# A change to a kernel

A Trainium2 kernel in raw Bass. Each change is traced through the code before it is run; then its result is given, and at the end why.

## The inputs

From the reference program:

~~~python
kernel_name = 'mk_gnn_preln_d2_gnn_r8_b52c8a'
~~~

The reference program's inputs, by name, type and shape:

~~~text
x: float32 [6250, 128]
src: int32 [106250]
dst: int32 [106250]
edge_attr_128: float32 [106250, 128]
edge_weight: float32 [106250]
L0_gnn_W_msg: float32 [384, 128]
L0_gnn_W_self: float32 [128, 128]
L1_gnn_W1_l: float32 [128, 128]
L1_gnn_b1_l: float32 [128]
L1_gnn_W1_r: float32 [128, 128]
L1_gnn_W2_l: float32 [128, 128]
L1_gnn_b2_l: float32 [128]
L1_gnn_W2_r: float32 [128, 128]
~~~

## The kernel

This version passes the check below. Parts that the changes do not touch are left out, as marked.

~~~python
from contextlib import ExitStack
import concourse.bass as bass
from concourse import mybir
P = 128
NODES, EDGES, FEATS = 6250, 106250, 128
BLOCKS = -(-NODES // P)
USED = BLOCKS * P
TILES = 13
CHUNK = P * TILES
CHUNKS = -(-EDGES // CHUNK)
LINE = CHUNKS * TILES
ACC = (BLOCKS + 1) * P
PAD_NODE = ACC - 1
EPS = 1e-5
UNROLL = 7
STEPS = BLOCKS // UNROLL
PARTS = ((0, 4), (4, 3))
# ... lines 18 to 21 left out
NCHUNK = GROUPS * GROUP
# ... lines 23 to 26 left out
COUNTED = 63
# ... lines 28 to 31 left out
SEGMENTS = ((0, 2), (2, 4), (4, 6), (6, 7))
# ... lines 33 to 38 left out
DENSE, DSUPER, PIECE = 12, 4, 4
DNODES = DSUPER * NCHUNK
DSUPERS = DENSE // DSUPER
PIECES = -(-BLOCKS // PIECE)
# ... lines 43 to 63 left out
def slots_of(i):
# ... lines 65 to 70 left out
    first = [f for f in tiles if f not in late]
# ... lines 72 to 78 left out
OWN_PARTS = ((0, 2), (2, 7))
# ... lines 80 to 82 left out
LATE = STEPS - 2
# ... lines 84 to 89 left out
def gnn_program(nc, x, src, dst, dst_lines, src_lines, factor_lines, edges, weights, biases, out):
# ... lines 91 to 104 left out
    node_rows = scratch("node_rows", (2, COUNTED * NCHUNK))
# ... lines 106 to 111 left out
    with ctx:
        def sb(name, shape, dt=f32):
            return ctx.enter_context(nc.sbuf_tensor(name, shape, dt))
        def ps(name, width=512):
# ... lines 116 to 123 left out
        REGION = GATHERED + 2 * STAGED
        home = sb("home", [P, 2 * USED + REGION])
        h_all, hT, region = home[:, 0:USED], home[:, USED:2 * USED], home[:, 2 * USED:2 * USED + REGION]
        h_sb = h_all.rearrange("p (t f) -> p t f", f=FEATS)
        halves = h_all.bitcast(f16).rearrange("p (t h f) -> p t h f", t=BLOCKS, h=2)
        sums_all = region[:, 0:ACCS].rearrange("p (n c) -> p n c", n=3)
        accA, accE, accN = (region[:, n * ACC:(n + 1) * ACC] for n in range(3))
        z_sb = accA[:, 0:USED].rearrange("p (t f) -> p t f", f=FEATS)
# ... lines 132 to 142 left out
        def carve(home, taken, width, dt=f32, partitions=P):
# ... lines 144 to 152 left out
        rest_sb = carve(high_home, late_high, UNROLL * FEATS).rearrange("p (t f) -> p t f", f=FEATS)
# ... lines 154 to 158 left out
        record_sb = carve(accN, in_accN, RECORD * LINE).rearrange("p (q r) -> p q r", r=RECORD)
        junk = [carve(accN, in_accN, LINE) for _ in range(2)]
        iota_i = carve(accN, in_accN, GCOLS + 1, i32)
        iota_step_i = carve(accN, in_accN, P, i32)
        point_first_i = carve(accN, in_accN, POINTS, i32)
        part_i32 = carve(accN, in_accN, 1, i32)
        point_first, line_lo, in_line, line_no, node_f, node_neg = (carve(accN, in_accN, POINTS) for _ in range(6))
        base_f, top_f = carve(accN, in_accN, CHUNKS, f32, 1), carve(accN, in_accN, CHUNKS, f32, 1)
        span_i = carve(accN, in_accN, CHUNKS, i32, 1)
        first_f = carve(accN, in_accN, POINTS + 1)
        group_size = carve(accN, in_accN, POINTS)
# ... lines 170 to 172 left out
        next_pick = [carve(accN, in_accN, P) for _ in range(2)]
# ... lines 174 to 176 left out
        ghot_all = carve(hT, in_hT, GROUPS * GW // 2, f16)
        own_hot = carve(hT, in_hT, NCHUNK // 2, f16)
        own_weight = carve(hT, in_hT, NCHUNK)
        node_sb = [carve(hT, in_hT, 2 * NCHUNK, f32, 1) for b in range(2)]
        sums_sb = carve(hT, in_hT, 2 * P)
        third_at = USED + in_hT[0]
        rows.append(carve(hT, in_hT, ROWS).rearrange("p (j f) -> p j f", j=TILES))
        rows_at = (2 * USED + ACCS, 2 * USED + ACCS + ROWS, third_at)
# ... lines 185 to 187 left out
        own_sb = carve(h_all, in_h, 2 * FEATS)
        piece_w = [carve(accN, in_N, PIECE * DNODES).rearrange("p (h a d) -> p h a d", h=2 * DSUPER, a=PIECE) for _ in range(2)]
        piece_h = [carve(accN, in_N, PIECE * FEATS).rearrange("p (a f) -> p a f", a=PIECE) for _ in range(2)]
        whot_all = [carve(accN, in_N, 4 * P, f16).rearrange("p (k n f) -> p k n f", k=4, n=2) for _ in range(2)]
        w_parts = [carve(accN, in_N, 2 * P).rearrange("p (n k) -> p n k", n=2) for _ in range(DTILES)]
        w_half = carve(accN, in_N, P // 2, f16)
        own_h = [carve(accN, in_N, FEATS) for _ in range(2)]
        own_hT = carve(accN, in_N, P)
        node_weight_rows = accN[0:BLOCKS, USED:USED + P]
# ... lines 197 to 205 left out
        node_weight = sb("node_weight", [P, BLOCKS])
# ... lines 207 to 209 left out
        w_sb = sb("w_sb", [P, 8, FEATS])
        bias_sb = sb("bias_sb", [P, 2, FEATS])
        iota_h = sb("iota_h", [P, GCOLS + 1], f16)
        ident = sb("ident", [P, P])
# ... lines 214 to 236 left out
        mark = sb("mark", [1, 2])
        table_mark = sb("table_mark", [1, len(SEGMENTS)])
        pool_turn = sb("pool_turn", [P, 1])
        psAE, psNS = ps("psAE", 1024), ps("psNS", 1024)
        psA, psE, psN = psAE[:, 0:512], psAE[:, 512:1024], psNS[:, 0:512]
# ... lines 242 to 245 left out
        turn_bank = [psN[:, :], psS[:, :]]
# ... lines 247 to 250 left out
        POOLED = PARTS[1][1]
# ... lines 252 to 279 left out
        piece_done, dense_read = sem("piece_done"), sem("dense_read")
        own_back = [sem(f"own_back{n}") for n in range(2)]
        weight_in, weight_turned, weight_kept = sem("weight_in"), sem("weight_turned"), sem("weight_kept")
        own_scaled = sem("own_scaled")
# ... lines 284 to 286 left out
        RUNS = ("main", "general")
# ... lines 288 to 295 left out
        added = [sem(f"added_{r}") for r in RUNS]
# ... lines 297 to 302 left out
        h_turned = [sem(f"h_turned{p}") for p in range(3)]
        hT_ready = [sem(f"hT_ready{p}") for p in range(3)]
# ... lines 305 to 310 left out
        node_out = [sem(f"node_out{b}") for b in range(2)]
        deg_in, inv_made, inv_out = sem("deg_in"), sem("inv_made"), sem("inv_out")
        counts_out = [sem(f"counts_out{h}") for h in range(2)]
        PASSES = (1, 2)
        ADDED = CHUNKS + 1 + DSUPERS
        halves_hi = [None] + [sem(f"halves_hi{p}") for p in PASSES]
        halves_lo = [None] + [sem(f"halves_lo{p}") for p in PASSES]
        ring_in = [None] + [[sem(f"ring_in{p}{r}") for r in range(2)] for p in PASSES]
        inv_in = [None] + [[sem(f"inv_in{p}{r}") for r in range(2)] for p in PASSES]
        rested = [None] + [sem(f"rested{p}") for p in PASSES]
        rest_kept = [None] + [sem(f"rest_kept{p}") for p in PASSES]
        super_done = [None] + [sem(f"super_done{p}") for p in PASSES]
        super_read = [None] + [sem(f"super_read{p}") for p in PASSES]
# ... lines 324 to 350 left out
        def pairs(engine, step):
            step(0, True, False)
            with engine.Fori(1, CHUNKS // 2 - 1) as i:
# ... lines 354 to 356 left out
        def _(sp):
# ... lines 358 to 384 left out
            def load_piece(g, n):
                at, b = g * PIECES + n, (g * PIECES + n) % 2
                lo, hi = n * PIECE, min(BLOCKS, (n + 1) * PIECE)
# ... lines 388 to 392 left out
                if at >= 2:
                    sp.wait_ge(piece_done, at - 1)
                sp.dma_start(piece_w[b][:, :, 0:hi - lo, :].rearrange("p h a d -> p h (a d)"),
                             weighted[g * 2 * DSUPER:(g + 1) * 2 * DSUPER, :, lo * HNODES:hi * HNODES].rearrange("h p n -> p h n")).then_inc(piece_in[b], 16)
                sp.dma_start(piece_h[b][:, 0:hi - lo, :], table_v[0][:, lo:hi, :]).then_inc(piece_in[b], 16)
            for i, c in enumerate(ORDER):
# ... lines 399 to 410 left out
                if c < COUNTED:
                    sp.wait_ge(kept, slot_end(i, "X"))
                    sp.dma_start(node_rows[:, c * NCHUNK:(c + 1) * NCHUNK].rearrange("(a r) n -> a r n", a=1),
                                 node_sb[b].rearrange("a (r n) -> a r n", r=2)).then_inc(node_out[b], 16)
                    t = i - OWN_MADE
                    if 0 <= t < BLOCKS:
                        sp.dma_start(own_rows[:, t * FEATS:(t + 1) * FEATS], own_sb[:, 0:FEATS]).then_inc(own_out, 16)
                    if i < BLOCKS:
                        if i == 0:
                            sp.wait_ge(fast_ready, 1)
                        sp.dma_start(own_h[b], table_v[0][:, i, :]).then_inc(own_in[b], 16)
                    for h in range(2):
                        sp.wait_ge(kept, slot_end(i, "C", (2, 4)[h]))
# ... lines 424 to 440 stand in the diff
                def load_counts(p, k):
                    sp.dma_start(ring[k % 2].rearrange("p (c n) -> p c n", c=SUPER),
                                 counts[k * SUPER:(k + 1) * SUPER, :, :].rearrange("c p n -> p c n")).then_inc(ring_in[p][k % 2], 16)
                def load_inverse(p, k):
                    sp.dma_start(inv_deg[k % 2], inv_row[k * SNODES:(k + 1) * SNODES].rearrange("(a n) -> a n", a=1)
                                 .to_broadcast([P, SNODES])).then_inc(inv_in[p][k % 2], 16)
                sp.wait_ge(added[0], ADDED)
# ... lines 448 to 451 left out
                for p in PASSES:
# ... lines 453 to 457 left out
                    else:
                        sp.wait_ge(super_done[1], SUPERS - 1)
                        load_counts(2, 0)
                        sp.wait_ge(super_read[1], SUPERS + 1)
                        load_inverse(2, 0)
                        sp.wait_ge(super_done[1], SUPERS)
                        load_counts(2, 1)
                        sp.wait_ge(super_read[1], SUPERS + 2)
                        load_inverse(2, 1)
                    for k in range(2, SUPERS):
                        sp.wait_ge(super_done[p], k - 1)
                        load_counts(p, k)
# ... lines 470 to 475 stand in the diff
                    sp.wait_ge(w_out[h], 16 * DENSE)
                sp.wait_ge(own_out, 16 * BLOCKS)
                sp.wait_ge(added[0], ADDED)
                sp.dma_start(h_sb, table_v[0]).then_inc(h_back, 16)
                for p in range(3):
                    if p == 0:
                        sp.wait_ge(added[0], ADDED)
# ... lines 483 to 490 left out
                    if p:
                        sp.wait_ge(h_ready[p], BLOCKS)
                        sp.dma_start(table_v[p], z_sb).then_inc(table_out[p], 16)
                    with sp.Fori(0, CHUNKS // 2 - 1) as i:
# ... lines 495 to 499 left out
            with sp.Fori(0, STEPS) as i:
                sp.wait_ge(out_ready, i * UNROLL + UNROLL)
                sp.dma_start(out.rearrange("p (t f) -> p t f", f=FEATS)[:, bass.ds(i * UNROLL, UNROLL), :],
                             z_sb[:, bass.ds(i * UNROLL, UNROLL), :]).then_inc(out_done, 16)
            sp.wait_ge(out_done, 16 * STEPS)
        @block.gpsimd
        def _(pool):
# ... lines 507 to 519 left out
            pool.affine_select(out=ident[:, :], in_=ones[:, :], compare_op=ALU.is_equal, fill=0.0,
# ... lines 521 to 526 left out
            for s in range(STEPS):
                pool.wait_ge(norm_ready[0], s + 1)
                lo, hi = s * UNROLL + PARTS[1][0], (s + 1) * UNROLL
                for t in range(lo, hi):
                    pool.tensor_scalar(h_sb[:, t, :], x_sb[:, t, :], rstd[:, t:t + 1], shift[:, t:t + 1], ALU.mult, ALU.add).then_inc(h_scaled, 1)
                pool.wait_ge(h_scaled, (s + 1) * POOLED)
                pool.tensor_scalar(h_sb[:, lo:hi, :], h_sb[:, lo:hi, :], 0.0, None, ALU.max).then_inc(h_pooled, 1)
# ... lines 534 to 565 left out
            def gather(p, tables_out, from_table):
                pool.wait_ge(*tables_out)
                pool.memset(pool_turn[:, :], 0.0).then_inc(turns, 1)
                def step(i, first):
                    for b in range(2):
                        pool.wait_ge(turns, i * 2 + (p * (CHUNKS + 1) + b + 1))
                        pool.wait_ge(src_in[1][b], i * 16 + (p * CHUNKS // 2 + 1) * 16)
                        if not first:
                            pool.wait_ge(rows_used[1], i * 2 + (p * CHUNKS + b - 1))
                        pool.tensor_tensor(pool_turn[:, :], eps_col[:, :], eps_col[:, :], ALU.add).then_inc(turns, 1)
                        rows_of(1, b, b, from_table)
                step(0, True)
                with pool.Fori(1, CHUNKS // 2) as i:
                    step(i, False)
                pool.wait_ge(turns, (p + 1) * (CHUNKS + 1))
# ... lines 581 to 587 stand in the diff
                    pool.memset(acc, 0.0).then_inc(acc_zero[1], 1)
                gather(0, (acc_zero[1], 3), table[0])
                for p in (1, 2):
                    pool.wait_ge(mixed[p - 1], BLOCKS)
                    pool.wait_ge(table_out[p], 16)
                    pool.wait_ge(h_turned[p], BLOCKS)
                    if p == 1:
                        pool.wait_ge(halves_lo[1], STEPS)
                    pool.memset(accA[:, :], 0.0).then_inc(acc_zero[1], 1)
                    if p == 1:
                        pool.memset(accN, 0.0).then_inc(acc_zero[1], 1)
                    gather(p, (table_out[p], 16), table[p])
        @block.scalar
        def _(act):
# ... lines 602 to 604 left out
            def deviations(p, i):
                act.wait_ge(var_ready[p], i * UNROLL + UNROLL)
                at = bass.ds(i * UNROLL, UNROLL)
                nc.scalar.activation(std[:, at], meanvar[:, at, 1], ACT.Sqrt, bias=eps_col[:, 0:1]).then_inc(std_ready[p], 1)
            def normal_rows(p, i, to):
                act.wait_ge(norm_ready[p], i + 1)
                for k in range(UNROLL - POOLED if p == 0 else UNROLL):
                    t = i * UNROLL + k
                    nc.scalar.activation(row(to, t), row(x_sb, t), ACT.Relu, bias=shift[:, bass.ds(t, 1)],
                                         scale=rstd[:, bass.ds(t, 1)]).then_inc(h_ready[p], 1)
            def high_half(p, i):
                at = bass.ds(i * UNROLL, UNROLL)
                act.wait_ge(h_ready[p], i * UNROLL + UNROLL)
                nc.scalar.activation(halves[:, at, 0, :], z_sb[:, at, :], ACT.Copy,
                                     scale=SCALE_1 if p == 1 else scaled[:, 0:1]).then_inc(halves_hi[p], 1)
            for s in range(STEPS + 1):
                if s < STEPS:
                    deviations(0, s)
                if s:
                    normal_rows(0, s - 1, h_sb)
            act.wait_ge(line_in, 32)
            nc.scalar.activation(record_sb[:, :, 1], line_now, ACT.Copy, scale=float(KEYS)).then_inc(record_made, 1)
            act.wait_ge(factor_in, 16)
            nc.scalar.activation(record_sb[:, :, 3], factor_line, ACT.Copy).then_inc(record_made, 1)
            act.wait_ge(parts_i, 3)
            nc.scalar.activation(record_sb[:, :, 2], work_b, ACT.Copy).then_inc(record_made, 1)
            act.wait_ge(picks_base, 1)
            for t in range(1, POINTS, 2):
# ... lines 633 to 635 left out
                nc.scalar.activation(junk[1], psL[t % 4][:, 0:LINE], ACT.Sign, bias=node_neg[:, t:t + 1], scale=-1.0,
                                     accum_out=in_line[:, t:t + 1])
                nc.scalar.activation(line_no[:, t:t + 1], psL[t % 4][:, LINE:LINE + 1], ACT.Copy).then_inc(line_read[1], 1)
# ... lines 639 to 642 left out
            nc.scalar.activation(accE, eps_col[:, 0:1].to_broadcast([P, ACC]), ACT.Copy, scale=0.0).then_inc(acc_zero[0], 1)
            def keep_sums(i, s):
# ... lines 645 to 647 left out
                nc.scalar.activation(sums_sb, psA[:, 0:2 * P], ACT.Copy).then_inc(sums_kept, 1)
            def keep_tile(i, q):
# ... lines 650 to 655 left out
                nc.scalar.activation(tile_of(t).rearrange("p r k -> p (r k)"), banks_of(i, "T", q)[1], ACT.Copy).then_inc(kept, 1)
            def keep_counts(i, k):
                act.wait_ge(made, slot_end(i, "C", k))
                for u in range(2):
# ... lines 660 to 662 left out
                    done = nc.scalar.activation(staged[h][:, :, at:at + 2 * GROUP], banks_of(i, "C", k)[u][:, 0:BCOLS].rearrange("p (d a) -> p a d", a=KEYS),
                                                ACT.Copy)
                done.then_inc(kept, 1)
            def keep_own(i):
                act.wait_ge(made, slot_end(i, "X"))
                one, other = banks_of(i, "X")
                if i >= 2:
                    act.wait_ge(node_out[i % 2], i // 2 * 16)
                done = nc.scalar.activation(node_sb[i % 2], one[0:1, 0:2 * NCHUNK], ACT.Copy)
                t = i - OWN_MADE
                if 0 <= t < BLOCKS:
# ... lines 674 to 676 left out
                    done = nc.scalar.activation(own_sb, one[:, 2 * P:4 * P], ACT.Copy)
                if 0 <= i - OWN_AT < BLOCKS:
                    done = nc.scalar.activation(own_hT, other[:, 0:P], ACT.Copy)
                done.then_inc(kept, 1)
            def weigh_hots(i, k):
# ... lines 682 to 685 left out
                for j in range(4):
                    t, at = divmod(c * GROUPS + 4 * k + j, P)
                    done = nc.scalar.activation(whot_all[k % 2][:, j, 0, :], ghot(4 * k + j)[1], ACT.Copy, scale=w_parts[t][:, 0, at:at + 1])
                done.then_inc(whot_ready, 1)
            def keep_weighted(i, k):
                act.wait_ge(made, slot_end(i, "W", k))
                for u in range(2):
# ... lines 693 to 695 left out
                    done = nc.scalar.activation(weighted_sb[h][:, :, at:at + 2 * GROUP], banks_of(i, "W", k)[u][:, 0:BCOLS].rearrange("p (d a) -> p a d", a=KEYS),
                                                ACT.Copy)
                done.then_inc(kept, 1)
            for i, c in enumerate(ORDER):
                if c >= DENSE:
                    keep_sums(i, c - DENSE)
                for at, kind, n in slots_of(i):
# ... lines 703 to 707 left out
                        keep_own(i)
                        if c < DENSE:
                            weigh_hots(i, 0)
                    else:
                        keep_weighted(at, n)
                        if n + 2 < 5:
# ... lines 714 to 736 stand in the diff
                    act.wait_ge(mix_read[1], t + width)
                    z = z_sb[:, bass.ds(t, width), :]
                    nc.scalar.activation(z, z, ACT.Relu).then_inc(h_ready[2], width)
            with act.If(fast):
                act.wait_ge(top_v, 6 + len(SEGMENTS))
                with act.Fori(0, STEPS) as i:
                    high_half(2, i)
            for n, (lo, hi) in enumerate(SEGMENTS):
                act.wait_ge(soft_max, n + 1)
                with act.Fori(lo, hi) as i:
                    for k in range(UNROLL):
                        t = i * UNROLL + k
                        nc.scalar.activation(hT[:, bass.ds(t * P, P)], row(z_sb, t), ACT.Exp,
                                             bias=shift[:, bass.ds(t, 1)], accum_out=rstd[:, bass.ds(t, 1)]).then_inc(soft_exp, 1)
                act.wait_ge(soft_exp, hi * UNROLL)
                nc.scalar.activation(std[:, lo * UNROLL:hi * UNROLL], rstd[:, lo * UNROLL:hi * UNROLL], ACT.Ln).then_inc(soft_ln, 1)
# ... lines 753 to 755 left out
        def _(pe):
            pe.wait_ge(consts, 12)
            pe.wait_ge(span_v, 2)
            nc.tensor.transpose(psS[0:1, 0:P], line_min[:, :], ident[:, :]).then_inc(span_t, 1)
            nc.tensor.transpose(psS[0:1, P:2 * P], line_max[:, :], ident[:, :]).then_inc(span_t, 1)
            def turn(p, lo, hi):
                for s in range(lo, hi):
                    for q, (at, width) in enumerate(PARTS):
                        first = s * UNROLL + at
                        if p == 0:
                            pe.wait_ge(h_back, 16)
                        else:
                            pe.wait_ge(h_ready[p], first + width)
                        if s:
                            pe.wait_ge(hT_ready[p], first + width - UNROLL)
                        for n in range(width):
                            last = nc.tensor.transpose(turn_bank[q][:, n * P:(n + 1) * P], (h_sb if p == 0 else z_sb)[:, first + n, :], ident[:, :])
                        last.then_inc(h_turned[p], width)
            TERMS = {0: ((accA, W_J), (accE, W_E)),
                     1: ((hT, W1_R), (accA, W1_L)), 2: ((hT, W2_R), (accA, W2_L))}
            def products(s, q, terms, bank):
                at, width = PARTS[q]
                for n in range(width):
                    columns = slice((s * UNROLL + at + n) * P, (s * UNROLL + at + n + 1) * P)
                    for k, (frm, w) in enumerate(terms):
                        last = nc.tensor.matmul(bank[:, n * FEATS:(n + 1) * FEATS], frm[:, columns], w_sb[:, w, :],
                                                start=(k == 0), stop=(k == len(terms) - 1))
                return last
            def mix(p, s):
                for q, (at, width) in enumerate(PARTS):
# ... lines 786 to 790 left out
            for t in range(POINTS):
# ... lines 792 to 797 left out
                for lo, hi in ((0, 512), (512, LINE + 1)):
                    for n in range(2):
                        last = nc.tensor.matmul(psL[t % 4][:, lo:hi], row_pick[:, t, :], dst_parts[n][:, lo:hi],
# ... lines 801 to 804 left out
            for n in range(2):
                last = nc.tensor.matmul(psE[:, 0:POINTS], next_pick[n], first_f[:, n:n + POINTS], start=(n == 0), stop=(n == 1))
# ... lines 807 to 810 left out
            for n in range(4):
                nc.tensor.transpose(psE[0:1, n * P:(n + 1) * P], test_cols[:, n:n + 1], ident[:, :]).then_inc(test_t, 1)
# ... lines 813 to 821 left out
            def node_sums(i):
# ... lines 823 to 831 left out
                if 0 <= t < BLOCKS:
                    pe.wait_ge(own_in[t % 2], (t // 2 + 1) * 16)
                    done = nc.tensor.transpose(other[:, 0:P], own_h[t % 2], ident[:, :])
                done.then_inc(made, 1)
            def both_of(s, b, j):
                at = rows_at[s % ROW_SETS] + j * FEATS
                apart = 2 * USED + edges_at + b * EDGE_WORDS - rows_at[s % ROW_SETS]
                one = home[:, at:at + FEATS]
                return bass.AP(one.tensor, one.offset, [one.ap[0], [apart, 2], one.ap[1]])
            def turn_sums(s):
                pe.wait_ge(sums_kept, s + 1)
                for n in range(2):
                    last = nc.tensor.transpose(psA[:, SUMS_AT + n * P:SUMS_AT + (n + 1) * P], sums_sb[:, n * P:(n + 1) * P], ident[:, :])
                last.then_inc(sums_turned, 1)
            def turn_tile(i, q):
                bank = slot(i, "T", q)[1]
                pe.wait_ge(tile_rel, q + 1)
                for r in range(RECORD):
                    last = nc.tensor.transpose(bank[:, r * P:(r + 1) * P], tile_words[:, :, r], ident[:, :])
                last.then_inc(made, 1)
            def sum_chunk(i):
                b, s = i % 2, ORDER[i] - DENSE
                pe.wait_ge(meta_in[0][b], (i // 2 + 1) * 16)
                if i:
                    pe.wait_ge(added[0], ADDS[i - 1])
                if s >= 0:
                    pe.wait_ge(rows_in[0][s % ROW_SETS], (s // ROW_SETS + 1) * (16 * TILES))
                for part, (lo, hi) in enumerate(HOT_PARTS):
                    pe.wait_ge(hot_ready[0], 2 * i + part + 1)
                    for j in range(lo, hi):
# ... lines 862 to 883 left out
            def dense_piece(g, n):
                at, b = g * PIECES + n, (g * PIECES + n) % 2
# ... lines 886 to 888 left out
                if n == 0 and g:
                    pe.wait_ge(dense_read, g)
                for a in range(n * PIECE, min(BLOCKS, (n + 1) * PIECE)):
                    done = nc.tensor.matmul(psE[:, 0:DNODES].rearrange("p (h d) -> p h d", h=2 * DSUPER), piece_h[b][:, a - n * PIECE, :],
                                            piece_w[b][:, :, a - n * PIECE, :], start=(a == 0), stop=(a == BLOCKS - 1))
                done.then_inc(piece_done, 1)
            for i, c in enumerate(ORDER):
# ... lines 896 to 900 left out
                for n_th, (at, kind, n) in enumerate(slots_of(i)):
# ... lines 902 to 916 left out
            fast = pe.value_load(fast_row[0:1, 0:1], min_val=0, max_val=1)
            def mix_first(terms):
                for s in range(STEPS + 2):
                    if s < STEPS:
                        for q, (at, width) in enumerate(PARTS):
# ... lines 922 to 924 left out
                    if 2 <= s < LATE + 2:
                        turn(1, s - 2, s - 1)
                pe.wait_ge(mix_read[0], BLOCKS)
            def sum_super(p, k):
                r = k % 2
                pe.wait_ge(ring_in[p][r], (k // 2 + 1) * 16)
                pe.wait_ge(super_read[p], k + 1)
                tiles = ring[r].rearrange("p (c a d) -> p c a d", c=SUPER, a=KEYS)
                for a in range(BLOCKS):
                    if a % UNROLL == 0 and k == 0:
                        pe.wait_ge(halves_lo[p], a // UNROLL + 1)
                    for n in range(2):
                        last = nc.tensor.matmul((psA, psE)[r][:, 0:SNODES].rearrange("p (c d) -> p c d", c=SUPER), halves[:, a, n, :], tiles[:, :, a, :],
# ... lines 938 to 946 stand in the diff
                        sum_super(p, k)
                        if k == 0:
                            if p == 1:
                                turn(1, LATE, STEPS)
                            else:
                                turn(2, STEPS - 1, STEPS)
                            pe.wait_ge(hT_ready[p], BLOCKS)
                        if k in MIX_AT:
                            pe.wait_ge(super_read[p], -(-(MIX_AT[k] + 1) * UNROLL * P // SNODES) + 2)
# ... lines 956 to 963 left out
                    pe.wait_ge(super_read[p], SUPERS + 2)
                    for q, (at, width) in enumerate(PARTS):
                        pe.wait_ge(mix_read[p], (STEPS - 2) * UNROLL + at + width)
                        products(STEPS - 1, q, TERMS[p][1:], psB[q]).then_inc(mixed[p], width)
                    if p == 1:
                        pe.wait_ge(mix_read[1], BLOCKS)
                        pe.wait_ge(top_v, 1 + len(SEGMENTS))
                        nc.tensor.transpose(psB[0][0:1, 0:P], top_col[:, :], ident[:, :]).then_inc(top_t, 1)
# ... lines 972 to 974 left out
            with pe.Else():
# ... lines 976 to 982 left out
                def segment_sums(p):
                    def step(i, first, last):
                        for b in range(2):
# ... lines 986 to 993 left out
                                pe.wait_ge(hot_ready[1], count)
                                return sum_window(p, b)
                            with pe.If(more):
                                with pe.Fori(0, more) as w:
                                    window().then_inc(win_done[1], 1)
                            window().then_inc(win_done[1], 1)
# ... lines 1000 to 1005 stand in the diff
                mix_first(TERMS[0] + ((accN, W_I),))
                turn(1, LATE, STEPS)
                pe.wait_ge(hT_ready[1], BLOCKS)
                for p in (1, 2):
                    segment_sums(p)
                    pe.wait_ge(sums_ready[p], 1)
                    for s in range(STEPS):
                        mix(p, s)
                    if p == 1:
                        turn(2, 0, STEPS)
                        pe.wait_ge(mix_read[1], BLOCKS)
                        pe.wait_ge(hT_ready[2], BLOCKS)
        @block.vector
        def _(dve):
# ... lines 1020 to 1032 left out
            def scales_of(p, s):
# ... lines 1034 to 1036 left out
                nc.vector.scalar_tensor_tensor(out=shift[:, at], in0=meanvar[:, at, 0], scalar=-1.0, in1=rstd[:, at],
                                               op0=ALU.mult, op1=ALU.mult).then_inc(norm_ready[p], 1)
            nc.vector.memset(prev_line[0:1, :], 0).then_inc(v_self, 1)
            chain[0] += 1
            def mask_sources():
                dve.wait_ge(bound_in, 16)
                settle(nc.vector.tensor_scalar(bound_row[:, :], bound_dst[:, :], float(DENSE * NCHUNK), float(NODES), ALU.is_lt, ALU.mult))
# ... lines 1044 to 1064 left out
            settle(nc.vector.tensor_scalar(line_lo[:, :], point_first[:, :], line_first[:, 0:1], -1.0, ALU.subtract, ALU.mult))
# ... lines 1066 to 1073 left out
            settle(nc.vector.tensor_scalar(first_key[:, :], node_f[:, :], float(KEYS), None, ALU.mult))
# ... lines 1075 to 1088 left out
            nc.vector.scalar_tensor_tensor(out=record_sb[:, :, 0], in0=line_now, scalar=float(KEYS), in1=work_a,
                                           op0=ALU.mult, op1=ALU.add).then_inc(record_made, 1)
# ... lines 1091 to 1099 left out
            settle(nc.vector.tensor_scalar(in_line[:, 1:POINTS:2], in_line[:, 1:POINTS:2], float(LINE), 0.5, ALU.add, ALU.mult))
            settle(nc.vector.scalar_tensor_tensor(out=in_line[:, :], in0=line_no[:, :], scalar=float(LINE), in1=in_line[:, :],
                                                  op0=ALU.mult, op1=ALU.add))
# ... lines 1103 to 1109 left out
            def judge():
                dve.wait_ge(next_t, 1)
                settle(nc.vector.tensor_tensor(group_size[:, :], psE[:, 0:POINTS], first_f[:, 0:POINTS], ALU.subtract))
# ... lines 1113 to 1115 left out
                settle(nc.vector.tensor_scalar(tests[0:1, 6:7], base_f[0:1, DENSE + 1:DENSE + 2], -1.0, None, ALU.mult))
                dve.wait_ge(test_t, 4)
                for n in range(4):
                    settle(nc.vector.tensor_reduce(tests[0:1, n:n + 1], psE[0:1, n * P:(n + 1) * P], AX.X, ALU.max))
                settle(nc.vector.tensor_tensor(tests[0:1, 2:3], tests[0:1, 2:3], tests[0:1, 3:4], ALU.max))
                settle(nc.vector.tensor_scalar(tests[0:1, 3:4], tests[0:1, 2:3], -1.0, None, ALU.mult))
                for n, most in enumerate((float(P), 0.0, 2.0 ** 15, -2.0 ** -3, 0.0, float(DENSE * NCHUNK - 1), float(-DENSE * NCHUNK))):
                    settle(nc.vector.tensor_scalar(tests[0:1, n:n + 1], tests[0:1, n:n + 1], most, None, ALU.is_le))
                nc.vector.tensor_reduce(fast_row[:, :], tests[0:1, :], AX.X, ALU.min).then_inc(fast_ready, 1)
            def add_own(i):
                t = i - OWN_ADDED
                if 0 <= t < BLOCKS:
                    dve.wait_ge(kept, slot_end(i - 1, "X"))
                    nc.vector.tensor_tensor(x_sb[:, t, :], x_sb[:, t, :], own_sb[:, FEATS:2 * FEATS], ALU.add).then_inc(own_added, 1)
            def keep_turned(p, lo, hi):
                for i in range(lo, hi):
                    for q, (at, width) in enumerate(PARTS):
                        dve.wait_ge(h_turned[p], i * UNROLL + (at + width))
                        nc.vector.tensor_copy(hT[:, (i * UNROLL + at) * P:(i * UNROLL + at + width) * P],
                                              turn_bank[q][:, 0:width * P]).then_inc(hT_ready[p], width)
# ... lines 1136 to 1146 left out
            def build_hots(g, b, weighted=True):
                for j in range(TILES):
                    last = nc.vector.tensor_scalar(onehot[:, j, :], iota_h[:, 0:P], dst_rel[b][:, j:j + 1],
                                                   factor[b][:, j:j + 1] if weighted else None, ALU.is_equal,
                                                   *([ALU.mult] if weighted else []))
# ... lines 1152 to 1161 left out
            def node_weights(i, c):
                dve.wait_ge(own_ready, i * OWN + 1)
                for t, at, k, n in tile_parts(c):
                    hot, weight = (o[:, k * GROUP:(k + n) * GROUP].rearrange("p (k n) -> p k n", n=GROUP) for o in (own_hot, own_weight))
                    last = nc.vector.tensor_tensor(weight, hot, tile_of(t)[:, 3, at:at + n].unsqueeze(2).to_broadcast([P, n, GROUP]), ALU.mult)
# ... lines 1167 to 1177 left out
            def count_groups(i, c):
# ... lines 1179 to 1183 left out
                for half, ks in enumerate((range(SPLIT), range(SPLIT, GROUPS))):
# ... lines 1185 to 1198 left out
            nc.vector.memset(mark[:, :], 0.0).then_inc(added[0], 1)
# ... lines 1200 to 1206 left out
            def add_sums(i, c, base):
# ... lines 1208 to 1213 left out
                dve.wait_ge(added[0], adds[0])
                adds[0] += 1
                if c >= DENSE:
                    to = sums_all[:, 0:2, bass.ds(base, P)]
                    nc.vector.tensor_tensor(to, to, psA[:, SUMS_AT:SUMS_AT + 2 * P].rearrange("p (n f) -> p n f", n=2), ALU.add).then_inc(added[0], 1)
                else:
                    to = accE[:, bass.ds(base, P)]
                    nc.vector.tensor_tensor(to, to, psA[:, 0:P], ALU.add).then_inc(added[0], 1)
            def low_hots(i, ks):
                c = ORDER[i]
                for k in ks:
                    if c * 5 + k >= 2:
                        dve.wait_ge(made, slot_end(i, "W", k - 2) if k >= 2 else slot_end(WHEN[c - 1], "W", k + 3))
                    for j in range(4):
                        t, at = divmod(c * GROUPS + 4 * k + j, P)
                        last = nc.vector.tensor_scalar(whot_all[k % 2][:, j, 1, :], iota_h[:, 0:P], tile_of(t)[:, 2, at:at + 1],
                                                       w_parts[t][:, 1, at:at + 1], ALU.is_equal, ALU.mult)
                    last.then_inc(whot_low, 1)
            def hot_parts(i):
                dve.wait_ge(rel_ready[0], i + 1)
                for part, (lo, hi) in enumerate(HOT_PARTS):
                    if i:
                        dve.wait_ge(win_done[0], 2 * (i - 1) + part + 1)
                    for j in range(lo, hi):
                        last = nc.vector.tensor_scalar(onehot[:, j, :], iota_h[:, 0:P], dst_rel[i % 2][:, j:j + 1],
                                                       factor[i % 2][:, j:j + 1], ALU.is_equal, ALU.mult)
                    last.then_inc(hot_ready[0], 1)
            def add_dense(g):
                dve.wait_ge(piece_done, (g + 1) * PIECES)
                dve.wait_ge(added[0], adds[0])
                adds[0] += 1
                to = accA[:, g * DNODES:(g + 1) * DNODES]
                nc.vector.tensor_tensor(to, to, psE[:, 0:DNODES], ALU.add).then_inc(dense_read, 1)
                dve.wait_ge(dense_read, g + 1)
                nc.vector.memset(mark[:, :], 0.0).then_inc(added[0], 1)
            hot_parts(0)
            for i, c in enumerate(ORDER):
# ... lines 1251 to 1258 left out
                for g in range(DSUPERS):
                    if i and (g, PIECES - 1) in PIECES_AT[i - 1]:
# ... lines 1261 to 1272 left out
            dve.wait_ge(added[0], ADDED)
            def low_half(p, i):
                at = bass.ds(i * UNROLL, UNROLL)
                dve.wait_ge(halves_hi[p], i + 1)
                nc.vector.scalar_tensor_tensor(out=halves[:, at, 1, :], in0=z_sb[:, at, :], scalar=SCALE_1 if p == 1 else scaled[:, 0:1],
                                               in1=halves[:, at, 0, :], op0=ALU.mult, op1=ALU.subtract).then_inc(halves_lo[p], 1)
            def weigh_own(s):
                columns = slice(s * UNROLL * P, (s + 1) * UNROLL * P)
                nc.vector.tensor_tensor(accN[:, columns], accN[:, columns], hT[:, columns], ALU.mult).then_inc(sums_ready[0], 1)
            def first_rows(scaled_own=False):
                for s in range(STEPS + 2):
                    if s < STEPS:
                        if scaled_own:
                            own_columns = slice(s * UNROLL * FEATS, (s + 1) * UNROLL * FEATS)
                            x_rows = x_sb[:, s * UNROLL:(s + 1) * UNROLL, :].rearrange("p t f -> p (t f)")
                            dve.wait_ge(own_scaled, (s + 1) * UNROLL)
                            nc.vector.tensor_tensor(x_rows, x_rows, accN[:, own_columns], ALU.add).then_inc(own_added, 1)
                            dve.wait_ge(own_added, BLOCKS + s + 1)
                        for q, (at, width) in enumerate(PARTS):
                            x_part = x_sb[:, s * UNROLL + at:s * UNROLL + at + width, :].rearrange("p t f -> p (t f)")
                            dve.wait_ge(mixed[0], s * UNROLL + at + width)
                            nc.vector.tensor_tensor(x_part, x_part, psB[s % 2 * 2 + q][:, 0:width * FEATS], ALU.add).then_inc(mix_read[0], width)
                    if 1 <= s <= STEPS:
                        scales_of(1, s - 1)
                    if s < STEPS:
# ... lines 1298 to 1305 stand in the diff
            def mixed_rows(p, s):
                for q, (at, width) in enumerate(PARTS):
                    t = s * UNROLL + at
                    dve.wait_ge(mixed[p], t + width)
                    nc.vector.tensor_tensor(z_sb[:, t:t + width, :], psB[q][:, 0:width * FEATS].rearrange("p (t f) -> p t f", f=FEATS),
                                            bias_of(p, width), ALU.add).then_inc(mix_read[p], width)
            def keep_rest(p):
                for q, (at, width) in enumerate(PARTS):
                    dve.wait_ge(rested[p], q + 1)
                    nc.vector.tensor_tensor(rest_sb[:, at:at + width, :], ps_rest[q][:, 0:width * FEATS].rearrange("p (t f) -> p t f", f=FEATS),
                                            bias_of(p, width), ALU.add).then_inc(rest_kept[p], 1)
            def last_rows(p):
                for q, (at, width) in enumerate(PARTS):
# ... lines 1319 to 1321 left out
                    nc.vector.tensor_tensor(z_sb[:, t:t + width, :], psB[q][:, 0:width * FEATS].rearrange("p (t f) -> p t f", f=FEATS),
                                            rest_sb[:, at:at + width, :], ALU.add).then_inc(mix_read[p], width)
            def keep_sums(p, k):
                dve.wait_ge(inv_in[p][k % 2], (k // 2 + 1) * 16)
                dve.wait_ge(super_done[p], k + 1)
                nc.vector.scalar_tensor_tensor(out=accA[:, k * SNODES:(k + 1) * SNODES], in0=(psA, psE)[k % 2][:, 0:SNODES],
                                               scalar=1.0 / SCALE_1 if p == 1 else unscale[:, 0:1], in1=inv_deg[k % 2],
                                               op0=ALU.mult, op1=ALU.mult).then_inc(super_read[p], 1)
            def soft_max_of(lo, hi):
                dve.wait_ge(mix_read[2], hi * UNROLL)
                nc.vector.tensor_reduce(shift[:, lo * UNROLL:hi * UNROLL], z_sb[:, lo * UNROLL:hi * UNROLL, :], AX.X, ALU.max,
                                        negate=True).then_inc(soft_max, 1)
            def output(n, lo, hi):
                dve.wait_ge(soft_ln, n + 1)
                at = slice(lo * UNROLL, hi * UNROLL)
                nc.vector.tensor_tensor(shift[:, at], shift[:, at], std[:, at], ALU.subtract).then_inc(soft_shift, 1)
                dve.wait_ge(soft_shift, n + 1)
                with dve.Fori(lo, hi) as i:
                    for k in range(UNROLL):
                        t = i * UNROLL + k
                        nc.vector.scalar_tensor_tensor(out=row(z_sb, t), in0=row(z_sb, t), scalar=shift[:, bass.ds(t, 1)],
                                                       in1=row(x_sb, t), op0=ALU.add, op1=ALU.add).then_inc(out_ready, 1)
            def top_of(n):
                lo, hi = SEGMENTS[n]
                dve.wait_ge(h_ready[2], hi * UNROLL)
                nc.vector.tensor_reduce(top_parts[:, n:n + 1], z_sb[:, lo * UNROLL:hi * UNROLL, :].rearrange("p t f -> p (t f)"),
                                        AX.X, ALU.max).then_inc(top_v, 1)
            dve.wait_ge(fast_ready, 1)
# ... lines 1350 to 1362 stand in the diff
                        keep_sums(p, k)
                        if k == 0:
                            keep_turned(p, LATE if p == 1 else STEPS - 1, STEPS)
                        if k in MIX_AT:
                            s = MIX_AT[k]
                            mixed_rows(p, s)
# ... lines 1369 to 1376 left out
                        if p == 1 and k in TURN_AT:
                            keep_turned(2, TURN_AT[k], TURN_AT[k] + 1)
                    if p == 1:
                        keep_turned(2, 5, 6)
# ... lines 1381 to 1397 left out
                    nc.vector.tensor_scalar(scale_bits[:, :], top_bits[:, :], -1.0, float((127 + 127 + 14) << 23), ALU.mult, ALU.add).then_inc(top_v, 1)
                    nc.vector.tensor_scalar(unscale[:, :], top_bits[:, :].bitcast(f32), 2.0 ** -14, None, ALU.mult).then_inc(top_v, 1)
                    dve.wait_ge(top_v, parts + 6)
                    with dve.Fori(0, STEPS) as i:
                        low_half(2, i)
            with dve.Else():
# ... lines 1404 to 1406 left out
                nc.vector.memset(mark[:, :], 0.0).then_inc(added[1], 1)
                def segment_sums(p):
                    lo, hi, by = ((0, 3, 1), (0, 3, 2), (0, 1, 1))[p]
                    load_window(0)
                    relative(1, 0, 0, p * CHUNKS // 2)
                    def step(i, first, last):
                        for b in range(2):
# ... lines 1414 to 1419 left out
                            def add(at, last_window=False):
# ... lines 1421 to 1424 left out
                                dve.wait_ge(added[1], count)
                                to = sums_all[:, lo:hi:by, bass.ds(at, P)]
                                if last_window:
                                    nc.vector.memset(mark[:, :], 0.0).then_inc(rows_used[1], 1)
                                nc.vector.tensor_tensor(to, to, psA[:, 0:3 * P].rearrange("p (n f) -> p n f", n=3)[:, lo:hi:by, :], ALU.add).then_inc(added[1], 1)
                            def at(w):
                                return nc.s_assert_within(base + w * P, 0, USED, skip_runtime_bounds_check_because=
                                                          "the last window starts at or below the chunk's greatest destination")
                            with dve.If(more):
                                with dve.Fori(0, more) as w:
# ... lines 1435 to 1444 left out
                    dve.wait_ge(added[1], dve.snap(wins, min_val=1, max_val=3 * CHUNKS * BLOCKS) + 1)
                segment_sums(0)
                keep_turned(0, 0, STEPS)
                dve.wait_ge(hT_ready[0], BLOCKS)
                for s in range(STEPS):
                    weigh_own(s)
                first_rows()
                keep_turned(1, LATE, STEPS)
                segment_sums(1)
                nc.vector.tensor_scalar(accN[:, 0:USED], accN[:, 0:USED], 1.0, None, ALU.max).then_inc(slow_self, 1)
                dve.wait_ge(slow_self, 1)
                nc.vector.reciprocal(accN[:, 0:USED], accN[:, 0:USED]).then_inc(slow_self, 1)
                dve.wait_ge(slow_self, 2)
                nc.vector.tensor_tensor(accA[:, 0:USED], accA[:, 0:USED], accN[:, 0:USED], ALU.mult).then_inc(sums_ready[1], 1)
                for s in range(STEPS):
                    mixed_rows(1, s)
                keep_turned(2, 0, STEPS)
                segment_sums(2)
                nc.vector.tensor_tensor(accA[:, 0:USED], accA[:, 0:USED], accN[:, 0:USED], ALU.mult).then_inc(sums_ready[2], 1)
                for s in range(STEPS):
                    mixed_rows(2, s)
                for n, (lo, hi) in enumerate(SEGMENTS):
                    soft_max_of(lo, hi)
                for n, (lo, hi) in enumerate(SEGMENTS):
                    output(n, lo, hi)
def kernel(x, src, dst, edge_attr_128, edge_weight, L0_gnn_W_msg, L0_gnn_W_self, L1_gnn_W1_l, L1_gnn_b1_l,
# ... lines 1471 to 1482 left out
    before = np.concatenate([np.zeros(1, lines.dtype), lines[:-1, -1]])
    w_msg = np.asarray(L0_gnn_W_msg)
    factors = padded(edge_weight, edges)
    arrays = {
        "x": padded(x, BLOCKS * P).reshape(BLOCKS, P, FEATS).transpose(1, 0, 2).reshape(P, BLOCKS * FEATS),
# ... lines 1488 to 1492 left out
        "edges": np.concatenate([padded(edge_attr_128, edges).reshape(-1, TILES * FEATS), dst_padded.view(np.float32).reshape(-1, TILES),
# ... lines 1494 to 1496 left out
        "biases": np.ascontiguousarray(np.broadcast_to(np.stack([np.asarray(L1_gnn_b1_l), np.asarray(L1_gnn_b2_l)]), (P, 2, FEATS))),
# ... lines 1498 to 1500 left out
    out = nc.dram_tensor("out", (P, BLOCKS * FEATS), mybir.dt.float32, kind="ExternalOutput").ap()
    gnn_program(nc, *aps, out)
    r = run_bass_kernel_spmd(nc, [arrays], core_ids=[0])
    return r.results[0]["out"].reshape(P, BLOCKS, FEATS).transpose(1, 0, 2).reshape(BLOCKS * P, FEATS)[:NODES]
~~~

## The check

Each version is built for the chip and then run in the instruction-level simulator with its race detector on. The run must end, and the outputs must be finite and agree with the reference within bounds. A version can fail by a data race, a semaphore race, a deadlock, NaN or inf, wrong values, a read of memory that it has not written, or a refusal by the build. The simulator fills memory that was never written with NaN and refuses most reads of bytes that still belong to an earlier tile.

## Change 1, to the kernel above

~~~diff
--- before.py
+++ after.py
@@ -424,17 +424,17 @@
                         sp.dma_start(counts[c * 2 + h, :, :], staged[h].rearrange("p a d -> p (a d)")).then_inc(counts_out[h], 16)
                     for g, n in PIECES_AT[i + 1]:
                         load_piece(g, n)
-            for b in range(2):
-                sp.wait_ge(node_out[b], 16 * (CHUNKS // 2 - b))
             sp.wait_ge(fast_ready, 1)
             fast = sp.value_load(fast_row[0:1, 0:1], min_val=0, max_val=1)
             with sp.If(fast):
                 sp.wait_ge(own_out, 16 * BLOCKS)
-                sp.wait_ge(added[0], ADDED)
-                sp.dma_start(node_weight_rows, node_rows[0, 0:USED].rearrange("(t p) -> t p", p=P)).then_inc(weight_in, 16)
+                sp.wait_ge(piece_done, DSUPERS * PIECES)
                 for n, (lo, hi) in enumerate(OWN_PARTS):
                     columns = slice(lo * UNROLL * FEATS, hi * UNROLL * FEATS)
                     sp.dma_start(accN[:, columns], own_rows[:, columns]).then_inc(own_back[n], 16)
+                for b in range(2):
+                    sp.wait_ge(node_out[b], 16 * (CHUNKS // 2 - b))
+                sp.dma_start(node_weight_rows, node_rows[0, 0:USED].rearrange("(t p) -> t p", p=P)).then_inc(weight_in, 16)
                 for h in range(2):
                     sp.wait_ge(counts_out[h], 16 * COUNTED)
                 sp.dma_start(deg_lines, node_rows[1, :].rearrange("(p n) -> p n", p=LINES)).then_inc(deg_in, 16)
@@ -470,6 +470,8 @@
                         sp.wait_ge(super_read[p], k + 1)
                         load_inverse(p, k)
             with sp.Else():
+                for b in range(2):
+                    sp.wait_ge(node_out[b], 16 * (CHUNKS // 2 - b))
                 for h in range(2):
                     sp.wait_ge(counts_out[h], 16 * COUNTED)
                 for h in range(2):
@@ -581,7 +583,12 @@
             pool.wait_ge(fast_ready, 1)
             fast = pool.value_load(fast_row[0:1, 0:1], min_val=0, max_val=1)
             with pool.If(fast):
-                pass
+                pool.wait_ge(weight_kept, 1)
+                for n, (lo, hi) in enumerate(OWN_PARTS):
+                    pool.wait_ge(own_back[n], 16)
+                    for t in range(lo * UNROLL, hi * UNROLL):
+                        pool.tensor_scalar(accN[:, t * FEATS:(t + 1) * FEATS], accN[:, t * FEATS:(t + 1) * FEATS], node_weight[:, t:t + 1], None,
+                                           ALU.mult).then_inc(own_scaled, 1)
             with pool.Else():
                 pool.wait_ge(added[0], ADDED)
                 for acc in (accA, accE, accN):
@@ -714,23 +721,22 @@
                             weigh_hots(at, n + 2)
                     if c < DENSE and (kind, n) == ("C", 2):
                         weigh_hots(i, 1)
+            def keep_turned_rows(s):
+                for q, (at, width) in enumerate(PARTS):
+                    first = s * UNROLL + at
+                    act.wait_ge(h_turned[1], first + width)
+                    nc.scalar.activation(hT[:, first * P:(first + width) * P], turn_bank[q][:, 0:width * P], ACT.Copy).then_inc(hT_ready[1], width)
+            act.wait_ge(weight_turned, 1)
+            nc.scalar.activation(node_weight[:, :], psE[:, 0:BLOCKS], ACT.Copy).then_inc(weight_kept, 1)
+            for s in range(STEPS + 2):
+                if s < STEPS:
+                    deviations(1, s)
+                if 1 <= s <= STEPS:
+                    normal_rows(1, s - 1, z_sb)
+                    high_half(1, s - 1)
+                if 2 <= s < LATE + 2:
+                    keep_turned_rows(s - 2)
             fast = act.value_load(fast_row[0:1, 0:1], min_val=0, max_val=1)
-            with act.If(fast):
-                act.wait_ge(weight_turned, 1)
-                nc.scalar.activation(node_weight[:, :], psE[:, 0:BLOCKS], ACT.Copy).then_inc(weight_kept, 1)
-                act.wait_ge(weight_kept, 1)
-                for n, (lo, hi) in enumerate(OWN_PARTS):
-                    act.wait_ge(own_back[n], 16)
-                    for t in range(lo * UNROLL, hi * UNROLL):
-                        nc.scalar.activation(accN[:, t * FEATS:(t + 1) * FEATS], accN[:, t * FEATS:(t + 1) * FEATS], ACT.Copy,
-                                             scale=node_weight[:, t:t + 1]).then_inc(own_scaled, 1)
-            deviations(1, 0)
-            with act.Fori(1, STEPS) as i:
-                deviations(1, i)
-                normal_rows(1, i - 1, z_sb)
-                high_half(1, i - 1)
-            normal_rows(1, STEPS - 1, z_sb)
-            high_half(1, STEPS - 1)
             with act.Fori(0, STEPS) as i:
                 for at, width in PARTS:
                     t = i * UNROLL + at
@@ -938,9 +944,9 @@
                                                 start=(a == 0 and n == 0), stop=(a == BLOCKS - 1 and n == 1))
                 last.then_inc(super_done[p], 1)
             with pe.If(fast):
-                pe.wait_ge(added[0], ADDED)
                 pe.wait_ge(weight_in, 16)
                 nc.tensor.transpose(psE[:, 0:BLOCKS], node_weight_rows, ident[0:BLOCKS, 0:BLOCKS]).then_inc(weight_turned, 1)
+                pe.wait_ge(added[0], ADDED)
                 mix_first(TERMS[0])
                 for p in PASSES:
                     for k in range(SUPERS):
@@ -1000,6 +1006,7 @@
                     step(0, True, False)
                     with pe.Fori(1, CHUNKS // 2) as i:
                         step(i, False, False)
+                nc.tensor.transpose(psE[:, 0:P], ident[:, :], ident[:, :]).then_inc(weight_turned, 1)
                 segment_sums(0)
                 turn(0, 0, STEPS)
                 pe.wait_ge(sums_ready[0], STEPS)
@@ -1298,8 +1305,6 @@
                         dve.wait_ge(mix_read[0], (s + 1) * UNROLL)
                         stats_of(1, s)
                     if s >= 2:
-                        if s < LATE + 2:
-                            keep_turned(1, s - 2, s - 1)
                         low_half(1, s - 2)
             def bias_of(p, width):
                 return bias_sb[:, p - 1, :].unsqueeze(1).to_broadcast([P, width, FEATS])
@@ -1350,13 +1355,13 @@
             fast = dve.value_load(fast_row[0:1, 0:1], min_val=0, max_val=1)
             settled = chain[0]
             with dve.If(fast):
+                for p in PASSES:
+                    nc.vector.memset(mark[:, p - 1:p], 0.0).then_inc(super_read[p], 2)
+                first_rows(True)
                 dve.wait_ge(deg_in, 16)
                 nc.vector.tensor_scalar(deg_lines, deg_lines, 1.0, None, ALU.max).then_inc(inv_made, 1)
                 dve.wait_ge(inv_made, 1)
                 nc.vector.reciprocal(deg_lines, deg_lines).then_inc(inv_made, 1)
-                for p in PASSES:
-                    nc.vector.memset(mark[:, p - 1:p], 0.0).then_inc(super_read[p], 2)
-                first_rows(True)
                 parts = len(SEGMENTS)
                 for p in PASSES:
                     for k in range(SUPERS):
~~~

### Trace

1. The hunks in order.
- SP: the `node_out` waits move into the branches. In the fast branch `piece_done >= DSUPERS*PIECES` replaces `added[0] >= ADDED`, and the `own_back` loads into `accN` go ahead of the `weight_in` load into `accN[0:49, 6272:6400]`.
- SP Else: gains the `node_out` waits.
- Pool fast branch: scales `accN` by `node_weight`, increments `own_scaled`.
- ACT: the weight copy from `psE` runs on both paths. The pass-1 loop is unrolled, and new `keep_turned_rows` copies `turn_bank` into `hT`, incrementing `hT_ready[1]`.
- PE fast: the transpose into `psE` goes ahead of the `ADDED` wait.
- PE Else: a dummy transpose of `ident` into `psE`, incrementing `weight_turned`.
- DVE `first_rows`: drops `keep_turned(1, s-2, s-1)`.
- DVE fast: the `super_read` memsets and `first_rows(True)` go before the degree reciprocal.

2. Constants. BLOCKS = 49, USED = 6272, STEPS = 7, LATE = 5, CHUNKS = 64, COUNTED = 63, DSUPERS = 3, PIECES = 13. So `piece_done` must reach 39, which matches one increment per `dense_piece`. For b = 0 and 1 the `node_out` waits are 512 and 496, that is 32 + 31 = 63 stores, every counted chunk.

3. Are the `own_back` loads early over `accN`? Live there in the main phase are `piece_w`, `piece_h`, `whot_all`, `w_parts`, `w_half`, `own_h`, `own_hT`. `piece_done >= 39` says that PE has finished reading every piece. Each piece holds stored weighted counts, so `whot_all` and `w_parts` were consumed on the way. `own_out >= 16*49` stands behind the transposes of `own_h` and the products of `own_hT` for all 49 rows. The DVE sums still to come write `sums_all[:, 0:2]`, `accE` or `accA`, never `accN`. No printed reader is left.

4. `node_weight_rows` lies at columns 6272 to 6399 of `accN`, past the 6272 columns of the `own_back` loads, so those DMAs do not overlap. The DRAM row `node_rows[0]` is read after all 63 stores are complete. The `deg_in` load also follows them.

5. Does the PE transpose overwrite `psE` before DVE has read the last dense sum? `add_dense` reads `psE[:, 0:DNODES]` and increments `dense_read`; the transpose now waits only for `weight_in`. `piece_done` says nothing of that read. The other orders are PE's own last `sum_chunk`, with `pe.wait_ge(added[0], ADDS[i - 1])` and `hot_ready[0]`, and the `node_out` chain through `own_ready`, which DVE increments in its queue. DVE calls `add_dense(g)` inside the loop, at the i after the final piece's slot. If that i is early enough, one of these waits covers it; if it is 63, none printed does. `PIECES_AT` and `ADDS` are left out, so this stays open, without a printed failure.

6. Next writer of `psE` after ACT's copy: `sum_super(1, 1)`. Its `super_read` wait, 2, is met by the memset alone. But `sum_super(1, 0)` ran first and waited for `halves_lo[1]` up to 7, which needs `halves_hi[1]` 7, issued on ACT after the weight copy. ACT is strict FIFO, so the copy is over. The Else path's segment sums are read from `psA`, another bank. What PE waits for ahead of the dummy transpose is in lines left out.

7. Pool: `wait_ge(weight_kept, 1)` follows ACT's write of `node_weight`, and `own_back[n] >= 16` follows the data. Operands are SBUF only, with a `[P, 1]` scalar, so the PSUM ban does not touch them. Part 0 has rows 0 to 13, part 1 rows 14 to 48: 49 increments. DVE waits 7, 14, ..., 49. Each instruction touches its own columns, in the same partitions it reads, so no Q7 core reads another's data.

8. ACT `keep_turned_rows`. Trip s = 2: waits `h_turned[1]` 4 and 7, writes `hT` columns 0:512 and 512:896, `hT_ready[1]` becomes 4, then 7. Trip s = 6: step 4, waits 32 and 35, `hT_ready[1]` ends at 35. PE's `turn` for step 1 waits 4 and 7 before reusing the two banks, so both are guarded.

9. Two engines now increment `hT_ready[1]`: can the wrong one meet a wait? PE's turn of step 5 waits 32 for q = 0, then 35 for q = 1. If DVE added 4 for step 5 while ACT's last 3 were outstanding, 32 + 4 = 36 would pass 35 falsely. DVE reaches `keep_turned(1, LATE, STEPS)` only after `low_half(1, 6)`, which waits `halves_hi[1]` 7. ACT issues `high_half(1, 6)` at s = 7, after step 4's copies at s = 6. Thus ACT's 35 are in before DVE adds anything. This holds on both branches, as `first_rows` precedes in both. The total is 35 + 14 = 49, what `hT_ready[p] >= BLOCKS` asks.

10. Does anybody still use `hT` when ACT writes it? In Else, `weigh_own` reads it; all seven run before `first_rows`, hence before `var_ready[1]`, which gates ACT. `mix_first` reads `accA`, `accE` and, in Else, `accN`, not `hT`. Main-phase users end before `mixed[0]` and the norm chain that gates `h_ready[1]`.

11. Is there a cycle? Take s = 4. ACT's `deviations(1, 4)` needs DVE's stats 4, which needs `mixed[0]` and scales of step 3, which need ACT's `deviations(1, 3)`, earlier. ACT's keep of step 2 needs PE's `turn(1, 2, 3)`, after products 4; that turn needs `h_ready[1]` 21, given by ACT at s = 3. DVE's `low_half(1, 2)` needs `halves_hi` 3, also from ACT's s = 3. Each dependency points backward. At the start: weight transpose, ACT copy, Pool scaling, DVE add; PE's products need only `ADDED`, already reachable.

12. DVE's degree work now follows `first_rows`. `first_rows` needs PE, ACT and Pool, and SP only for the earlier `own_back`, `weight_in`; SP's inverse path can stall meanwhile without closing a loop. May `deg_lines` be overwritten meanwhile? Formerly the inverse store read it with nothing printed ordering it against `first_rows`, which suggests separate storage, though its carving is left out.

13. ACT's `value_load` of `fast` is later than before. `bass.ds` with Python integers already serves `deviations(0, s)` and `normal_rows(0, ...)`. The ACT copy is fp32 PSUM to SBUF, at most 512 columns, one bank. Else now supplies `weight_turned`, so ACT does not hang there.

14. Weighing: shared counter, `accN` and `hT` reuse all close on printed waits. The riskiest new access is the transpose into `psE` ahead of `ADDED`; the line that would close it is `pe.wait_ge(added[0], ADDS[i - 1])` in the last chunks, dependent on an unseen schedule. If it fails, a data race on `psE` is the first thing met. The forecast is a pass, with that reservation.

Verdict before the run: it passes the check (chance of passing: 69 in 100).

### Result

The version failed with a data race.

~~~text
PsumBankConflict: PSUM bank conflict (core 0): PE WRITE(psAE) and the earlier DVE READ(psAE) both use PSUM bank 1, partitions 0-31, and nothing orders them: the earlier instruction is DVE instruction #4112 and engine PE is only synchronized with DVE instructions through #4111.
Prior Instruction I-23121 : DVE TensorTensor wait:S[added_main]>=66 out=[dt.float32@home_set+13344:[[42566, 128], [1, 400]]] in=[dt.float32@home_set+13344:[[42566, 128], [1, 400]], dt.float32@psAE_set+512:[[1024, 128], [1, 400]]] op=AluOpType.add  update:S[dense_read]++1
Current Instruction I-11710 :  PE Matmult wait:S[weight_in]>=16 out=[dt.float32@psAE_set+512:[[1024, 128], [1, 49]]] in=[dt.float32@ident_set:[[128, 49], [1, 49]], dt.float32@home_set+31616:[[42566, 49], [1, 128]]] start_tensor_calc=True stop_tensor_calc=True is_transpose=True tile_size=(64, 128) tile_position=(0, 0)  update:S[weight_turned]++1
~~~

## Trying a fix

Step 5 found this fault: the weight transpose waits only for `weight_in`. The DVE add at `home` 13344 = 12544 + 2 * 400 is `add_dense(2)`, width 400, in bank 1, and its `dense_read` increment was never awaited. PE must wait for `DSUPERS` reads. The Else dummy transpose has no printed wait either, so one wait ahead of the branch serves both.

~~~diff
--- before.py
+++ after.py
@@ -944,4 +944,5 @@
                                                 start=(a == 0 and n == 0), stop=(a == BLOCKS - 1 and n == 1))
                 last.then_inc(super_done[p], 1)
+            pe.wait_ge(dense_read, DSUPERS)
             with pe.If(fast):
                 pe.wait_ge(weight_in, 16)
~~~

`dense_read` ends at 3, one increment per `add_dense`, each attached to the instruction that reads `psE`. Waiting for 3 orders both transposes after the last read, while the last chunk's sum may still be outstanding. No cycle arises: the third add needs only `piece_done` 39 and earlier sums, all issued by PE before. The remaining risk lies in the unprinted carving of `deg_lines` and in the early `accN` loads, which the first fault may have hidden. Chance of passing: 77 in 100.

The patched version passed the check.

The run confirms that one wait for the third `dense_read`, ahead of the branch, cures the fault; the patched version was not run on a chip. It keeps the early transpose and covers the Else transpose as well, whose need no run tested alone. "was never awaited" is too wide: `add_dense` itself has `dve.wait_ge(dense_read, g + 1)`. It was PE that never awaited the third.

## Why change 1 failed

A write to a PSUM bank must be ordered after the completion of another engine's earlier read of the same bank and quadrant. Before the change, `pe.wait_ge(added[0], ADDED)` gave the transpose that order.

A chip would be exposed too. The Trainium skill's PSUM page says that hardware does not arbitrate a TensorE write against a VectorE read of one bank and quadrant, raising `PSUM_COLLISION`. Whether the timing brings the overlap was not measured.

The trace in hindsight. Step 5 found the exact pair and then left it open "without a printed failure". Step 14 ranked it the riskiest access, named `pe.wait_ge(added[0], ADDS[i - 1])` as the line that might close it, and forecast a pass all the same. That a wait placed for another purpose also covered the last read was assumed, not shown.

The printed code pointed the other way. The diff moves the `ADDED` wait below the transpose and puts nothing for `psE` in its place, and `if n == 0 and g` with `pe.wait_ge(dense_read, g)` gives 1 and 2, never 3. Step 5's remark that `piece_done` says nothing of the read was right.

Step 13 treated the Else transpose into `psE` only as a supplier of `weight_turned`. Step 6 had left the waits ahead of it to the lines left out, and its bank was not tested against the same read; the patched version's wait ahead of the branch orders it. The recounts in steps 2, 8 and 9 hold.

To carry over. When a wait is moved below a write to a PSUM bank, name the last access to that bank and quadrant by each other engine, and find a wait that counts its completion or something ordered after it, as `ADDED` did here. A count of the matmuls that filled the bank does not order the read that drains it.
